# A change to a kernel

A Trainium2 kernel in raw Bass. Each change is traced through the code before it is run; then its result is given, and at the end why.

## The inputs

The reference program's inputs, by name, type and shape:

~~~text
L0_attn_x: float32 [1, 2048, 256]
L0_attn_Wq: float32 [256, 2048]
L0_attn_Wk: float32 [256, 2048]
L0_attn_Wv: float32 [256, 2048]
L0_attn_Wa: float32 [256, 2048]
L0_attn_ba: float32 [2048]
L0_attn_Wb: float32 [256, 16]
L0_attn_bb: float32 [16]
L0_attn_Wg: float32 [256, 2048]
L0_attn_Wo: float32 [2048, 256]
L0_attn_qconv_w: float32 [2048, 4]
L0_attn_qconv_b: float32 [2048]
L0_attn_kconv_w: float32 [2048, 4]
L0_attn_kconv_b: float32 [2048]
L0_attn_vconv_w: float32 [2048, 4]
L0_attn_vconv_b: float32 [2048]
L0_attn_ln_g: float32 [128]
L0_attn_ln_b: float32 [128]
L0_ffn_gate_w: float32 [8, 256]
L0_ffn_gate_bias: float32 [8]
L0_ffn_shared_gw: float32 [704, 256]
L0_ffn_shared_dw: float32 [256, 352]
L0_ffn_up_w: float32 [8, 352, 256]
L0_ffn_down_w: float32 [8, 256, 176]
~~~

## The kernel

This version passes the check below. Parts that the changes do not touch are left out, as marked.

~~~python
import concourse.bass as bass
from concourse import mybir
from contextlib import ExitStack
FP32 = mybir.dt.float32
ALU = mybir.AluOpType
ACT = mybir.ActivationFunctionType
AXIS = mybir.AxisListType
T, HID = 2048, 256
H, D = 16, 128
TAPS = 4
E, TOPK = 8, 2
HE, HS = 176, 352
EPS = 1e-5
SCALE = float(D) ** -0.5
KT = HID // 128
# ... lines 16 to 26 left out
C = 64
R = 4
J = C // R
NCH = T // C
HC = H * C
HJ = H * J
# ... lines 33 to 40 left out
class Count:
    def __init__(self, sem, per, unit=1, ahead=0):
        self.sem, self.per, self.unit, self.ahead = sem, per, unit, ahead
    def at(self, turn, k):
        return turn * (self.per * self.unit) + (self.ahead * self.per + k) * self.unit
    def start(self, eng):
        if self.ahead:
            eng.sem_inc(self.sem, self.ahead * self.per * self.unit)
def normalize_rows(nc, dve, act_wait, done, x, xc, sq, stat, n, base, signal_var):
    mean, ssq, var = stat[:, 0:n], stat[:, n:2 * n], stat[:, 2 * n:3 * n]
# ... lines 51 to 62 left out
def project_inputs(nc, ident, x_d, wb_d, bb_d, wpack_d, scr, nbeta_d):
    ctx = ExitStack()
    with ctx:
        sb = lambda name, shape: ctx.enter_context(nc.sbuf_tensor(name, shape, FP32))
        sem = lambda name: ctx.enter_context(nc.semaphore(name))
# ... lines 68 to 90 left out
        TURNS = H // 2
# ... lines 92 to 213 left out
        def _(act):
# ... lines 215 to 230 left out
            with act.Fori(0, TURNS) as t:
                for s in range(2):
                    act.wait_ge(w_ld[s].sem, w_ld[s].at(t, 1))
                    act.wait_ge(st_qkv[s].sem, st_qkv[s].at(t, 0))
                    for i in range(NTA + 1):
# ... lines 236 to 257 left out
                        for p in range(2):
                            act.wait_ge(ag_full[p].sem, ag_full[p].at(t, s * NTA + i + 1))
                            bias = w[:, s, WCOLS + CCOLS - 1:WCOLS + CCOLS] if p == 0 else 0.0
                            t0, t1 = tile_span(i)
# ... lines 262 to 266 left out
        def _(pe):
# ... lines 268 to 289 left out
            with pe.Fori(0, TURNS) as t:
                for s in range(2):
                    pe.wait_ge(w_ld[s].sem, w_ld[s].at(t, 1))
                    wp = w[:, s, 0:WCOLS].rearrange("p (j k c) -> p j k c", j=WPROJ, k=KT)
                    for i in range(NTA):
                        n = s * NTA + i
                        t0, t1 = tile_span(i)
# ... lines 297 to 303 left out
                        for p in range(2):
                            pe.wait_ge(ag_free[p].sem, ag_free[p].at(t, n))
                            for kt in range(KT):
                                last = nc.tensor.matmul(psAG[p][:, 0:t1 - t0], wp[:, A_ + p, kt, :],
                                                        xT[:, kt, HALO + t0:HALO + t1],
                                                        start=kt == 0, stop=kt == KT - 1)
                            last.then_inc(ag_full[p].sem, 1)
# ... lines 311 to 328 stand in the diff
    if g == NCH:
# ... lines 330 to 336 stand in the diff
JOBS = [(g, *job) for g in range(-1, NCH + 2) for job in chunk_jobs(g)]
OUT_ROWS = [((0, 0, 2),), ((1, 1, 2),), ((2, 2, 2),), ((3, 3, 1), (0, 2, 1)), ((1, 3, 1), (0, 3, 1))]
RING = 5
PAIRS = 6
# ... lines 341 to 359 left out
def recurrence(nc, ident, scr, nbeta_d, wo_d, lng_d, lnb_d, att_d):
    ctx = ExitStack()
    with ctx:
        sb = lambda name, shape: ctx.enter_context(nc.sbuf_tensor("B_" + name, shape, FP32))
        sem = lambda name: ctx.enter_context(nc.semaphore("B_" + name))
        wo = sb("wo", [128, H, HID])
# ... lines 366 to 370 left out
        source = sb("source", [128, 2 * R])
        KQ = sb("KQ", [128, 2, 3, H, C])
        A = sb("A", [128, 2, H, C])
        C0, G = sb("C0", [128, H, C]), sb("G", [128, H, C])
        ones = sb("ones", [128, 1])
        HC2 = C // 2
        HJ2 = H * J // 2
        X = sb("X", [128, PAIRS, HJ2])
        RR = sb("RR", [128, H, J])
# ... lines 380 to 386 stand in the diff
        WT = sb("WT", [128, J, H, R])
        WE = sb("WE", [128, H, C])
        WC = WE[:].rearrange("p h c -> p (h c)")
# ... lines 390 to 396 stand in the diff
        O, SQ = sb("O", [128, H, C]), sb("SQ", [128, H, C])
        sdev, rdev = sb("sdev", [128, 8]), sb("rdev", [128, 8])
        OG = sb("OG", [128, H, 2 * C])
# ... lines 400 to 407 left out
        for n, job in enumerate(JOBS):
            seen[n % RING] += 1
            place[job] = (n % RING, seen[n % RING])
        full = [sem(f"bank{b}_full") for b in range(RING)]
        cl, wol = Count(sem("const_ld"), 2, 16), Count(sem("wo_ld"), 1, 16)
        NCONST, NZERO = 40, 4
        const, zeros = Count(sem("const"), NCONST), Count(sem("zeros"), NZERO)
# ... lines 415 to 424 stand in the diff
        cont = Count(sem("contact_copied"), 8)
        ap = Count(sem("leaf_terms"), J)
        ws = Count(sem("w_solved"), J, 1, 1)
        wt = Count(sem("w_decayed"), J)
# ... lines 429 to 432 left out
        kl, kc = Count(sem("leaf_keys"), 2), Count(sem("block_keys"), 3)
# ... lines 434 to 436 left out
        prc = Count(sem("p_rest_copied"), JM // 2, 1, 1)
# ... lines 438 to 447 stand in the diff
                eng.wait_ge(c.sem, c.at(index, k))
        def loaded(eng, what, g):
            wait(eng, ld[what][g % 2], g // 2, 1)
        def masked(n):
            return {0: (bd, 1), 1: (bd, 2), 2: (bda, 1), 3: (bda, 2), 4: (bd, 3), 5: (bd, 4)}[n]
        def taken(g, kind, *rest):
# ... lines 454 to 473 stand in the diff
            eng.wait_ge(full[b], k)
            return ring[b]
        FQ = SQ[:].rearrange("p h c -> p (h c)")
# ... lines 477 to 485 stand in the diff
        @block.sync
        def _(sp):
# ... lines 488 to 490 left out
            def load(what, s, at):
                dst = {"K": KQ[:, s, 0], "KB": KQ[:, s, 1], "Q": KQ[:, s, 2], "A": A[:, s], "C0": C0[:], "G": G[:]}[what]
                count = {"C0": ldc, "G": ldg}.get(what) or ld[what][s]
                sp.dma_start(dst, scr[scratch[what]][:, :, bass.ds(at, C)]).then_inc(count.sem, 16)
# ... lines 495 to 499 left out
            sp.dma_start(wo[:], wo_d).then_inc(wol.sem, 16)
            def store(u):
                wait(sp, am, u, 1)
                sp.dma_start(att_d[(u + 1) * (2 * C):(u + 2) * (2 * C), :], att[:]).then_inc(ast.sem, 16)
            for g in range(NCH):
                at, n = (g + 1) * C, (g + 1) % 2
                if g + 1 < NCH:
                    wait(sp, ktok, g, 0)
# ... lines 508 to 524 stand in the diff
            for what in ("K", "KB", "A", "Q"):
                loaded(sp, what, NCH - 2)
                loaded(sp, what, NCH - 1)
            wait(sp, ldc, NCH, 0)
            wait(sp, ldg, NCH, 0)
        @block.gpsimd
        def _(pool):
# ... lines 532 to 583 left out
            def decayed_w(o):
                w, a, x = by_row(W[:]), by_row(A[:, o % 2]), as_rows(WX[:])
                wait(pool, ws, o + 1, 0)
                wait(pool, oc, o - 1, 2)
                tt(x[:, 1:6:2], a[:, 1:4], w[:, 0:3], ALU.mult).then_inc(awm.sem, 1)
                wait(pool, awm, o, 1)
# ... lines 590 to 607 stand in the diff
                gl = Gs[p][:, :, b >> p:(b >> p) + 1].to_broadcast([128, H, n])
                wait(pool, gb, 2 * g + b // 8, 3)
                for which in range(2):
# ... lines 611 to 614 left out
                    dst = Q[:, g % 2, :, r0:r0 + n] if which else P[:, :, r0:r0 + n]
                    tt(dst, dst, gl, ALU.mult).then_inc(psc.sem, 1)
            def scale_left(g, j):
# ... lines 618 to 621 left out
                gr = Gs[p][:, :, (r0 // R) >> p].unsqueeze(1).unsqueeze(3).to_broadcast([128, n // R, H, R])
                dst = WT[:, (r0 - n) // R:r0 // R]
# ... lines 624 to 647 stand in the diff
            dve.wait_ge(const.sem, NCONST)
            nc.vector.tensor_reduce(source[:], ident[:].rearrange("p (l h r) -> p l r h", l=2, h=H), AXIS.X, ALU.add)\
# ... lines 650 to 657 left out
            def decays(i):
                h, g = i % 2, i // 2
                s = g % 2
# ... lines 661 to 667 stand in the diff
                J2 = J // 2
                rr = RR[:, :, J2 * h:J2 * (h + 1)]
                tt(rr, ar[:, 1], ar[:, 2], ALU.mult).then_inc(dec.sem, 1)
                tt(fr[:, 1], ar[:, 0], ar[:, 1], ALU.mult).then_inc(dec.sem, 1)
                tt(br[:, 1], ar[:, 2], ar[:, 3], ALU.mult).then_inc(dec.sem, 1)
                wait(dve, dec, i, 1)
                tt(br[:, 0], rr, ar[:, 3], ALU.mult).then_inc(dec.sem, 1)
                wait(dve, dec, i, 2)
                tt(fr[:, 2], fr[:, 1], ar[:, 2], ALU.mult).then_inc(dec.sem, 1)
                wait(dve, dec, i, 5)
# ... lines 678 to 731 stand in the diff
                wait(dve, wxc, o, 1)
                wait(dve, awm, o, (2, 2, 1, 3, 3)[n])
                ps = take_bank(dve, o + 1, "qk", n)
                x = WX[:, 2 * n:2 * n + 2]
                tt(x, ps[:].rearrange("p (n c) -> p n c", n=2), x, ALU.mult).then_inc(yv.sem, 1)
            def invert(o):
                wait(dve, sd, o, 1)
                nc.vector.reciprocal(rdev[:], sdev[:]).then_inc(rd.sem, 1)
            def norm(o):
                for i in range(2):
                    ps = take_bank(dve, o + 1, "rstd", i)
                    x = O[:, 8 * i:8 * (i + 1), :]
                    tt(x, x, ps[:].rearrange("p (h c) -> p h c", h=8), ALU.mult).then_inc(on.sem, 1)
            def att_sum(u):
                ps = take_bank(dve, 2 * u + 3, "wo", 1)
                wait(dve, atc, u, 1)
                tt(att[:], att[:], ps[:, 0:HID], ALU.add).then_inc(am.sem, 1)
# ... lines 749 to 753 left out
            def scale_leaf(g, j, which):
# ... lines 755 to 762 left out
                dst = Q[:, g % 2, :, r0:r0 + R] if which else P[:, :, r0:r0 + R]
# ... lines 764 to 776 left out
            def chunk(g):
                here, nxt = 2 * g + 1, 2 * g + 2
                more = g + 1 < NCH
                for j in range(J):
# ... lines 781 to 797 left out
                    nc.vector.tensor_reduce(W[:, :, lf], eq, AXIS.X, ALU.add).then_inc(ws.sem, 1)
                    wait(dve, ws, g, j + 1)
# ... lines 800 to 804 left out
                    if j % 2 == 0:
                        scale_leaf(g, j, 0)
# ... lines 807 to 857 stand in the diff
            row_pairs(0)
            for part in (1, 2, 3):
                leaf_solution(0, part)
            mask_gram(-1, 0)
# ... lines 862 to 869 left out
        def _(act):
            copy = lambda out, in_: nc.scalar.activation(out, in_, ACT.Copy)
# ... lines 872 to 876 left out
            nc.scalar.activation(nlng[:], lng[:], ACT.Copy, scale=-1.0).then_inc(nlg.sem, 1)
            def decay_copies(i):
# ... lines 879 to 885 stand in the diff
                copy(leafwise(B[:], h)[:, 2], ar[:, 3]).then_inc(dcp.sem, 1)
            def leaf_keys(i):
                h, g = i % 2, i // 2
                loaded(act, "K", g)
                if h:
                    wait(act, ow, g, 2)
                    wait(act, bd, g, 1)
                else:
                    wait(act, ow, g - 1, 4)
                    wait(act, bd, g - 1, 3)
                c0 = HC2 * h
                copy(KL[:], KQ[:, g % 2, 0][:, :, c0:c0 + HC2].rearrange("p h (j r) -> p j h r", r=R)).then_inc(kl.sem, 1)
            def block_keys(i):
                h, g = i % 2, i // 2
                kx, c0 = KQ[:, g % 2, 0], HC2 * h
                if h:
                    wait(act, bd, g, 2)
                else:
                    wait(act, bd, g, 0)
                    wait(act, bda, g, 0)
                copy(KC[:, 0].rearrange("p (h t) -> p h t", h=H), kx[:, :, c0:c0 + 16]).then_inc(kc.sem, 1)
                if h == 0:
                    copy(KC[:, 1:3].rearrange("p n (h t) -> p (n h) t", t=32), kx[:, :, 0:32]).then_inc(kc.sem, 1)
            def leaf_diagonals(i):
                h, g = i % 2, i // 2
                n, x = NC[:, h], slice(HC2 * h, HC2 * (h + 1))
                by_leaf = lambda ap: ap.rearrange("p h (j r) -> p h j r", r=R)
                wait(act, dec, i, DEC)
                wait(act, ldc, g, 1)
                wait(act, ws, g - 1, 8 * h + 8)
# ... lines 916 to 930 stand in the diff
                    copy(dst, ps[:].rearrange("p (h q t) -> p q h t", h=4, q=2)[:, q]).then_inc(cont.sem, 1)
            def mask_gram_act(g, i):
                ps = take_bank(act, g, "gram", i)
                v = lambda ap: ap.rearrange("p (n m c) -> p n m c", n=4, m=4)
                for m in range(4):
                    last = nc.scalar.activation(v(BD[:, i, :])[:, :, m], v(ps[:])[:, :, m], ACT.Copy,
                                                scale=masks[:, 2, 32 * m:32 * m + 1])
                last.then_inc(bda.sem, 1)
            def rest_copy(g, j):
# ... lines 940 to 943 left out
                copy(P[:, :, r0 + R:r0 + n], m[:, :, R:n]).then_inc(prc.sem, 1)
            def state_copy(g, i):
                ps = take_bank(act, g, "update", i)
                wait(act, stg, g, 4)
                copy(ST[:, i % 2 + 8 * (i // 2):8 * (i // 2) + 8:2, :], ps[:].rearrange("p (h v) -> p h v", h=4))\
                    .then_inc(stu.sem, 1)
            def w_rows_copy(o):
# ... lines 951 to 959 stand in the diff
            def deviation(o):
                ps = take_bank(act, o + 1, "var", 0)
                wait(act, rd, o - 1, 1)
                nc.scalar.activation(sdev[:], ps[:, 0:8], ACT.Sqrt, bias=eps[:, 0:1]).then_inc(sd.sem, 1)
            def affine(o):
                wait(act, on, o, 2)
                wait(act, nlg, 0, 1)
                nc.scalar.activation(O[:], O[:], ACT.Identity, scale=nlng[:, 0:1], bias=lnb[:, 0:1]).then_inc(aff.sem, 1)
# ... lines 968 to 973 left out
            def chunk(g):
                more = g + 1 < NCH
                contact_copy(g, 0)
                contact_copy(g, 1)
                for j in range(J):
                    if j and j % 2 == 0:
                        rest_copy(g, j - 1)
                    if j < JM:
# ... lines 982 to 992 left out
                        copy(WL[:, 0:w_], psT[:, 0:w_]).then_inc(wl.sem, 1)
                    if j == 13:
                        wait(act, wsc, g, 6)
                        wait(act, wsc0, g, 6)
                        copy(w_end(0, 12), w_leaves(0, 12)).then_inc(wec.sem, 1)
                    if j == 0:
                        leaf_keys(2 * g + 1)
# ... lines 1000 to 1027 stand in the diff
                        elif j == 7:
                            centered_copy(g - 1, 1)
                        elif j == 8:
# ... lines 1031 to 1037 left out
                wait(act, wt, g, J)
                wait(act, wsc, g, JM // 2)
                wait(act, wsc0, g, JM // 2 + 1)
                copy(w_end(12, J), w_leaves(12, J)).then_inc(wec.sem, 1)
                for i in range(2):
                    wait(act, wtp, g, i + 1)
                    wait(act, stu, g, 0)
                    copy(WTOK[:, 4 * i:4 * i + 4, :].rearrange("p n c -> p (n c)"), psM[:, 512 * i:512 * (i + 1)]).then_inc(wtok.sem, 1)
                w_rows_copy(g)
                for i in range(4):
                    state_copy(g, i)
# ... lines 1049 to 1054 stand in the diff
                chunk(g)
            o = NCH - 1
# ... lines 1057 to 1063 left out
        def _(pe):
            mm = nc.tensor.matmul
# ... lines 1066 to 1068 left out
            def shared_job(g, job):
                kind, n = job[0], job[-1]
# ... lines 1071 to 1080 left out
                elif kind == "own":
# ... lines 1082 to 1086 left out
                    for m in range(2):
                        i = 2 * n + m
                        r0 = HC2 * h + 2 * R * i
                        last = mm(ps[:, 256 * m:256 * (m + 1)], KL[:, 2 * i:2 * i + 2].rearrange("p l h r -> p (l h r)"),
# ... lines 1091 to 1110 stand in the diff
                    loaded(pe, "KB", gi)
                    loaded(pe, "Q", gi)
# ... lines 1113 to 1116 left out
                    for (j, i), (bank, col) in grams.items():
# ... lines 1118 to 1122 left out
                        rs = 128
# ... lines 1124 to 1134 left out
                elif kind == "decay":
                    wait(pe, g4, g, 1)
                    for m in range(4):
# ... lines 1138 to 1144 stand in the diff
                    if n == 0:
                        last = mm(ps[:, HJ:2 * HJ], center[:], WX[:, 1], start=False, stop=True)
                    else:
                        mm(ps[:], center[:], WX[:, 3:6:2], start=False, stop=False)
# ... lines 1149 to 1155 left out
                elif kind == "rstd":
                    wait(pe, rd, g - 1, 1)
                    for m in range(4):
                        i = 4 * n + m
                        last = nc.tensor.transpose(ps[:, 128 * m:128 * (m + 1)],
# ... lines 1161 to 1167 stand in the diff
                elif kind == "update":
                    wait(pe, stg, g, 4)
                    mm(ps[:], ident[:], ST[:, n % 2 + 8 * (n // 2):8 * (n // 2) + 8:2, :], start=True, stop=False)
                    return ps, filled
                last.then_inc(filled, 1)
            def update(g, n, ps, filled):
                wait(pe, wtok, g, n // 2 + 1)
                wait(pe, ktok, g, 2)
# ... lines 1176 to 1180 left out
            def chunk(g):
                s = g % 2
# ... lines 1183 to 1190 stand in the diff
                        tiles, hp = (1, H) if p == 0 else (1 << (p - 1), 128 // n)
                        rs = hp * n
# ... lines 1193 to 1204 left out
                        if p == 0:
                            wait(pe, ow, g, 2 if j < 8 else 4)
# ... lines 1207 to 1213 left out
                        for q in range(2):
                            if q:
# ... lines 1216 to 1222 stand in the diff
                                          BD[0:rs, bank, col + rs * q:col + rs * (q + 1)], start=q == 1,
                                          stop=q == 1 or i == tiles - 1)
# ... lines 1225 to 1227 left out
                wait(pe, ap, g, J)
# ... lines 1229 to 1244 left out
def feed_forward(nc, ident, x_d, att_d, gate_d, gbias_d, wg_d, wu_d, wd_d, out_d):
    ctx = ExitStack()
    with ctx:
        sb = lambda name, shape: ctx.enter_context(nc.sbuf_tensor("C_" + name, shape, FP32))
        sem = lambda name: ctx.enter_context(nc.semaphore("C_" + name))
        NT = TF // 128
        wg, wu = sb("wg", [128, KT, HROWS]), sb("wu", [128, KT, HROWS])
        wd = sb("wd", [128, MT, HID])
        gate, gbias = sb("gate", [128, KT, E]), sb("gbias", [128, E])
# ... lines 1254 to 1256 left out
        x, at = sb("x", [128, 2, NT, HID]), sb("at", [128, 2, NT, HID])
# ... lines 1258 to 1261 left out
        key, pick, tmp, wsel = [sb(n, [128, NT, E]) for n in ("key", "pick", "tmp", "wsel")]
# ... lines 1263 to 1274 left out
        x1m, ln, var = Count(sem("x1_made"), 1), Count(sem("ln"), 6), Count(sem("var"), 1)
        sd, xnm = Count(sem("std"), 1), Count(sem("xn_made"), 1)
# ... lines 1277 to 1286 left out
        def wait(eng, c, index, k):
            eng.wait_ge(c.sem, c.at(index, k))
# ... lines 1289 to 1369 left out
                def step(ins):
                    n[0] += 1
                    ins.then_inc(rt.sem, 1)
                    wait(dve, rt, i, n[0])
# ... lines 1374 to 1539 left out
~~~

## The check

Each version is built for the chip and then run in the instruction-level simulator with its race detector on. The run must end, and the outputs must be finite and agree with the reference within bounds. A version can fail by a data race, a semaphore race, a deadlock, NaN or inf, wrong values, a read of memory that it has not written, or a refusal by the build. The simulator fills memory that was never written with NaN and refuses most reads of bytes that still belong to an earlier tile.

## Change 1, to the kernel above

~~~diff
--- before.py
+++ after.py
@@ -311,18 +311,23 @@
                     pe.wait_ge(ag_full[1].sem, ag_full[1].at(t, (s + 1) * NTA))
                     pe.sem_inc(w_used[s].sem, 1)
 def leaf_jobs(g, j):
-    out = {0: [("qk", 0), ("qk", 1)], 1: [("qk", 2)], 2: [("qk", 3)], 4: [("qk", 4)], 5: [("oc", 0)], 6: [("oc", 1)],
-           9: [("var", 0)], 11: [("rstd", 0), ("rstd", 1)]}
-    here = {1: [("own", 1, 0), ("own", 1, 1)], 2: [("gram", 1)], 3: [("kk", 1, 0), ("kk", 1, 1)], 7: [("gram", 4)],
-            8: [("gram", 5), ("decay", 0), ("decay", 1)], 10: [("decay", 2), ("decay", 3)],
-            11: [("ktok", 0), ("ktok", 1)], 13: [("update", 0)], 14: [("update", i) for i in (1, 2, 3)]}
-    nxt = {10: [("own", 0, 0), ("own", 0, 1)], 12: [("kk", 0, 0), ("kk", 0, 1)], 13: [("gram", 0)]}
-    wo = {7: [("wo", 0)], 11: [("wo", 1)]}
-    jobs = list(nxt.get(j, [])) if g + 1 < NCH else []
-    jobs += out.get(j, []) if g and j == 11 else []
-    jobs += here.get(j, [])
-    jobs += out.get(j, []) if g and j != 11 else []
-    return jobs + (wo.get(j, []) if g % 2 and g >= 3 else [])
+    first, last, out, wo = g == 0, g + 1 == NCH, g > 0, g % 2 and g >= 3
+    jobs = {0: [("own", 1, 0), ("own", 1, 1)],
+            1: out and [("qk", 0), ("qk", 1)],
+            2: [("kk", 1, 0), ("kk", 1, 1), ("gram", 1)],
+            3: out and [("qk", 2), ("qk", 3)],
+            4: (out and [("qk", 4)] or []) + [("gram", 3)],
+            5: out and [("oc", 0)],
+            6: out and [("oc", 1)],
+            7: [("gram", 4)] + (wo and [("wo", 0)] or []),
+            8: [("gram", 5), ("decay", 0), ("decay", 1)],
+            9: ([] if last else [("own", 0, 0), ("own", 0, 1)]) + (out and [("var", 0)] or []),
+            10: [("decay", 2), ("decay", 3), ("ktok", 0), ("ktok", 1)],
+            11: ([] if last else [("kk", 0, 0), ("kk", 0, 1)]) + (out and [("rstd", 0), ("rstd", 1)] or []),
+            12: ([] if last else [("gram", 0)]) + [("update", 0)],
+            13: [("update", 1)] + (wo and [("wo", 1)] or []),
+            14: [("update", 2), ("update", 3)]}
+    return jobs.get(j) or []
 def chunk_jobs(g):
     if g < 0:
         return [("own", 0, 0), ("own", 0, 1), ("kk", 0, 0), ("kk", 0, 1), ("gram", 0)]
@@ -330,7 +335,7 @@
         return [("qk", n) for n in range(5)] + [("oc", 0), ("oc", 1), ("var", 0), ("rstd", 0), ("rstd", 1)]
     if g > NCH:
         return [("wo", 0), ("wo", 1)]
-    jobs = [("contact", i) for i in range(4)] + [("gram", i) for i in (2, 3)]
+    jobs = [("contact", i) for i in range(4)] + [("gram", 2)]
     for j in range(J):
         jobs += leaf_jobs(g, j)
     return jobs
@@ -380,7 +385,7 @@
         F, B = sb("F", [128, 2, H, C]), sb("B", [128, H, C])
         Gs = [None] + [sb(f"G{i}", [128, H, J >> i]) for i in range(1, 5)]
         NC = sb("NC", [128, 2, H, J // 2, R * (R + 1)])
-        TMP = sb("TMP", [128, H, J // 2, 6])
+        TMP = sb("TMP", [128, HJ2, 6])
         ST = sb("ST", [128, H, 128])
         P, Q = sb("P", [128, H, C]), sb("Q", [128, 2, H, C])
         W = sb("W", [128, H, C])
@@ -390,7 +395,8 @@
         KL = sb("KL", [128, J // 2, H, R])
         KC = sb("KC", [128, 3, 256])
         BD = sb("BD", [128, 6, 512])
-        OWN = sb("OWN", [128, 2, J // 2, 2, H, 2 * R])
+        OWN = sb("OWN", [128, J // 2, 2, H, 2 * R])
+        KS, QS = sb("KS", [128, 2 * R, H * J // 4]), sb("QS", [128, 2, 2 * R, H, J // 2])
         KTOK, WTOK = sb("KTOK", [128, 8, 128]), sb("WTOK", [128, 8, 128])
         WL = sb("WL", [128, 512])
         WX = sb("WX", [128, 10, H * J])
@@ -415,10 +421,11 @@
         ld = {x: [Count(sem(f"ld_{x}{s}"), 1, 16) for s in range(2)] for x in ("K", "KB", "Q", "A")}
         ldc, ldg = Count(sem("ld_C0"), 1, 16), Count(sem("ld_G"), 1, 16)
         ow = Count(sem("own_grams_masked"), 4)
+        ks, qs = Count(sem("k_rows_sorted"), 1), Count(sem("q_rows_sorted"), 1)
         dec, dcp = Count(sem("decays"), DEC), Count(sem("decay_copies"), 2)
         gb, nc0 = Count(sem("block_decays"), 3), Count(sem("leaf_diagonals"), 3)
         g4 = Count(sem("g4"), 1)
-        nl, nlc = Count(sem("nl"), 2), Count(sem("nl_copy"), 1)
+        nl, nlc = Count(sem("nl"), 3), Count(sem("nl_copy"), 2)
         ncs = Count(sem("leaf_solutions"), NCS)
         bd, bda = Count(sem("grams_masked"), 4), Count(sem("grams_masked_act"), 2)
         ktok, wtok, wtp = Count(sem("ktok"), 2, 1, 1), Count(sem("wtok"), 2), Count(sem("wtok_ps"), 2)
@@ -438,10 +445,10 @@
         mq = Count(sem("q_merged"), JM, 1, 1)
         stg, stu = Count(sem("state_decayed"), 4), Count(sem("state_updated"), 4, 1, 1)
         awm, wxc = Count(sem("decayed_w"), 3), Count(sem("w_rows_copied"), 1)
-        yv, fq = Count(sem("y_terms"), 5), Count(sem("fq_made"), 1)
+        yv, fq = Count(sem("y_terms"), 5), Count(sem("fq_made"), 2)
         oc, sqd = Count(sem("o_centered"), 2), Count(sem("o_squared"), 1)
         sd, rd, on = Count(sem("sdev"), 1), Count(sem("rdev"), 1), Count(sem("o_normed"), 2)
-        aff, nlg, og = Count(sem("o_affine"), 1), Count(sem("negative_gain"), 1), Count(sem("o_gated"), 1)
+        aff, nlg, og = Count(sem("o_affine"), 1), Count(sem("negative_gain"), 1), Count(sem("o_gated"), 4)
         atc, am, ast = Count(sem("att_first_half"), 1), Count(sem("att_made"), 1), Count(sem("att_st"), 1, 16)
         def wait(eng, c, index, k):
             if c.at(index, k) > 0:
@@ -454,20 +461,21 @@
             n = rest[-1]
             if kind == "kk":
                 i = g * 2 + (1 if rest[0] else 2)
-                return (nl, i, 2) if n else (nlc, i, 1)
+                return (nlc, i, n + 1), (nl, i, 2 + n)
             if kind == "own":
-                return ow, g + 1 - rest[0], 2 * rest[0] + n + 1
+                return (ow, g + 1 - rest[0], 2 * rest[0] + n + 1),
             if kind == "gram":
-                return masked(n)[0], g + (n == 0), masked(n)[1]
+                return (masked(n)[0], g + (n == 0), masked(n)[1]),
             if kind == "wo":
-                return am if n else atc, (g - 3) // 2, 1
+                return (am if n else atc, (g - 3) // 2, 1),
             return {"contact": (cont, g, n + 5), "ktok": (ktok, g, n + 1), "decay": (stg, g, n + 1),
                     "update": (stu, g, n + 1), "qk": (yv, g - 1, n + 1), "oc": (oc, g - 1, n + 1),
-                    "var": (sd, g - 1, 1), "rstd": (on, g - 1, n + 1)}[kind]
+                    "var": (sd, g - 1, 1), "rstd": (on, g - 1, n + 1)}[kind],
         def open_bank(pe, *job):
             n = JOBS.index(job)
             if n >= RING:
-                wait(pe, *taken(*JOBS[n - RING]))
+                for use in taken(*JOBS[n - RING]):
+                    wait(pe, *use)
             return ring[n % RING], full[n % RING]
         def take_bank(eng, *job):
             b, k = place[job]
@@ -477,9 +485,9 @@
         def leaf_decay(g):
             return F[:, g % 2].rearrange("p h (j r) -> p h j r", r=R)[:, :, :, R - 1]
         def by_row(ap):
-            return ap.rearrange("p h (j r) -> p r h j", r=R)
+            return ap.rearrange("p h (n l r) -> p r l h n", l=2, r=R)
         def as_rows(ap):
-            return ap.rearrange("p n (h j) -> p n h j", h=H)
+            return ap.rearrange("p k (l h n) -> p k l h n", l=2, h=H)
         def leafwise(ap, h):
             return ap[:, :, HC2 * h:HC2 * (h + 1)].rearrange("p h (j r) -> p r h j", r=R)
         block = ctx.enter_context(nc.Block())
@@ -508,17 +516,17 @@
                     for what in ("K", "KB", "Q"):
                         load(what, n, at)
                     wait(sp, awm, g - 1, 3)
-                    wait(sp, nl, 2 * g - 1, 2)
+                    wait(sp, nl, 2 * g - 1, 3)
                     load("A", n, at)
                 if g:
-                    wait(sp, og, g - 2, 1)
+                    wait(sp, og, g - 2, 4)
                     load("G", 0, (g - 1) * C)
                 if g + 1 < NCH:
                     wait(sp, nc0, 2 * g + 1, 3)
                     load("C0", n, at)
                 if g % 2 and g >= 3:
                     store((g - 3) // 2)
-            wait(sp, og, NCH - 2, 1)
+            wait(sp, og, NCH - 2, 4)
             load("G", 0, T - C)
             store(NCH // 2 - 1)
             wait(sp, ast, NCH // 2, 0)
@@ -590,18 +598,19 @@
                 tt(x[:, 7:9], a[:, 2:4], x[:, 1:4:2], ALU.mult).then_inc(awm.sem, 1)
                 wait(pool, awm, o, 2)
                 tt(x[:, 9], a[:, 3], x[:, 7], ALU.mult).then_inc(awm.sem, 1)
-            def decayed_q(o):
-                leaves = lambda ap: ap.rearrange("p h (j r) -> p h j r", r=R)
+            def decayed_q(o, n):
+                r = slice(2 * n, 2 * n + 2)
                 wait(pool, mq, o + 1, 0)
                 wait(pool, sd, o - 1, 1)
-                tt(FQ.rearrange("p (r h j) -> p h j r", r=R, h=H), leaves(Q[:, o % 2]), leaves(F[:, o % 2]), ALU.mult)\
-                    .then_inc(fq.sem, 1)
-            def gate(o):
+                tt(FQ.rearrange("p (r l h n) -> p r l h n", r=R, l=2, h=H)[:, r], by_row(Q[:, o % 2])[:, r],
+                   by_row(F[:, o % 2])[:, r], ALU.mult).then_inc(fq.sem, 1)
+            def gate(o, n):
                 wait(pool, aff, o, 1)
                 wait(pool, ldg, o, 1)
                 if o % 2 == 0:
                     wait(pool, am, o // 2 - 1, 1)
-                tt(OG[:, :, C * (o % 2):C * (o % 2 + 1)], O[:], G[:], ALU.mult).then_inc(og.sem, 1)
+                h = slice(4 * n, 4 * n + 4)
+                tt(OG[:, h, C * (o % 2):C * (o % 2 + 1)], O[:, h], G[:, h], ALU.mult).then_inc(og.sem, 1)
             def scale_right(g, j):
                 p, n, r0 = merge_of(j)
                 b = (r0 - n) // R
@@ -624,24 +633,30 @@
                 tt(dst, dst, gr, ALU.mult).then_inc(wsc.sem, 1)
             block_decays(0)
             for g in range(NCH):
+                gates = lambda *parts: [gate(g - 2, n) for n in parts if g >= 2]
                 scale_right(g, 1)
+                gates(0)
                 scale_left(g, 1)
-                if g >= 2:
-                    gate(g - 2)
+                gates(1)
                 scale_right(g, 3)
+                gates(2)
                 scale_left(g, 3)
+                gates(3)
                 block_decays(2 * g + 1)
-                if g:
-                    decayed_q(g - 1)
                 for j in (5, 7, 9, 11, 13):
+                    if g and j < 9:
+                        decayed_q(g - 1, (j - 5) // 2)
                     scale_right(g, j)
                     scale_left(g, j)
                 if g + 1 < NCH:
                     block_decays(2 * g + 2)
                 decayed_w(g)
-            gate(NCH - 2)
-            decayed_q(NCH - 1)
-            gate(NCH - 1)
+            for n in range(4):
+                gate(NCH - 2, n)
+            for n in range(2):
+                decayed_q(NCH - 1, n)
+            for n in range(4):
+                gate(NCH - 1, n)
         @block.vector
         def _(dve):
             tt = nc.vector.tensor_tensor
@@ -661,7 +676,7 @@
                 loaded(dve, "A", g)
                 wait(dve, dcp, i, 2)
                 wait(dve, wt, g - 1, 8 * h + 8)
-                wait(dve, fq, g - 2, 1)
+                wait(dve, fq, g - 2, 2)
                 wait(dve, gb, i - 4, 1)
                 wait(dve, nc0, i - 4, 1)
                 ar, fr, br = leafwise(A[:, s], h), leafwise(F[:, s], h), leafwise(B[:], h)
@@ -678,54 +693,62 @@
                 tt(fr[:, 3], fr[:, 2], ar[:, 3], ALU.mult).then_inc(dec.sem, 1)
             def row_pairs(i):
                 h, g = i % 2, i // 2
-                J2 = J // 2
-                xr, ar = as_rows(X[:]), leafwise(A[:, g % 2], h)
+                x = slice(HC2 * h, HC2 * (h + 1))
+                xr, ar = as_rows(X[:]), by_row(A[:, g % 2, :, x])
+                rr = RR[:, :, J // 2 * h:J // 2 * (h + 1)].rearrange("p h (n l) -> p l h n", l=2)
                 wait(dve, dec, i, 1)
                 loaded(dve, "A", g)
-                ps = take_bank(dve, g if h else g - 1, "kk", h, 1)
-                pr = ps[:, 0:3 * HJ2].rearrange("p (n h j) -> p n h j", n=3, h=H)
-                tt(xr[:, 4], pr[:, 1], RR[:, :, J2 * h:J2 * (h + 1)], ALU.mult).then_inc(nl.sem, 1)
-                tt(xr[:, 3::2], pr[:, 0::2], ar[:, 1:3], ALU.mult).then_inc(nl.sem, 1)
+                rows = lambda ps: as_rows(ps[:, 0:3 * HJ2].rearrange("p (k x) -> p k x", k=3))
+                wait(dve, nlc, i, 1)
+                ps = rows(take_bank(dve, g if h else g - 1, "kk", h, 0))
+                tt(xr[:, 3], ps[:, 1], ar[:, 1], ALU.mult).then_inc(nl.sem, 1)
+                tt(xr[:, 4], ps[:, 2], rr, ALU.mult).then_inc(nl.sem, 1)
+                wait(dve, nlc, i, 2)
+                ps = rows(take_bank(dve, g if h else g - 1, "kk", h, 1))
+                tt(xr[:, 5], ps[:, 1], ar[:, 2], ALU.mult).then_inc(nl.sem, 1)
             def leaf_solution(i, part):
                 h = i % 2
-                xr, n = as_rows(X[:]), NC[:, h]
+                n = NC[:, h].rearrange("p h (n l) c -> p l h n c", l=2)
+                xr, tmp = as_rows(X[:]), TMP[:].rearrange("p (l h n) c -> p l h n c", l=2, h=H)
                 def row(t_, a, b):
-                    return n[:, :, :, 5 * t_ + a:5 * t_ + b]
+                    return n[:, :, :, :, 5 * t_ + a:5 * t_ + b]
                 def coef(k, cols):
-                    return xr[:, k].unsqueeze(3).to_broadcast([128, H, J // 2, cols])
+                    return xr[:, k].unsqueeze(4).to_broadcast([128, 2, H, J // 4, cols])
                 def step(k, need, out, in0, in1, op):
                     if need > 2:
                         wait(dve, ncs, i, need - 2)
                     tt(out, in0, in1, op).then_inc(ncs.sem, 1)
                 if part == 1:
                     wait(dve, nc0, i, 3)
-                    wait(dve, nlc, i, 1)
-                    wait(dve, nl, i, 2)
+                    wait(dve, nlc, i, 2)
+                    wait(dve, nl, i, 3)
                     step(3, 1, row(1, 1, 2), coef(0, 1), row(0, 1, 2), ALU.mult)
-                    step(4, 2, TMP[:, :, :, 0:1], coef(0, 1), row(0, 0, 1), ALU.mult)
-                    step(5, 4, row(1, 0, 1), row(1, 0, 1), TMP[:, :, :, 0:1], ALU.add)
-                    step(6, 0, TMP[:, :, :, 1:3], coef(3, 2), row(0, 0, 2), ALU.mult)
+                    step(4, 2, tmp[:, :, :, :, 0:1], coef(0, 1), row(0, 0, 1), ALU.mult)
+                    step(5, 4, row(1, 0, 1), row(1, 0, 1), tmp[:, :, :, :, 0:1], ALU.add)
+                    step(6, 0, tmp[:, :, :, :, 1:3], coef(3, 2), row(0, 0, 2), ALU.mult)
                     step(7, 0, row(2, 1, 3), coef(1, 2), row(1, 1, 3), ALU.mult)
                 elif part == 2:
-                    step(8, 7, TMP[:, :, :, 0:1], coef(1, 1), row(1, 0, 1), ALU.mult)
-                    step(9, 8, row(2, 0, 1), row(2, 0, 1), TMP[:, :, :, 0:1], ALU.add)
-                    step(10, 9, row(2, 0, 2), row(2, 0, 2), TMP[:, :, :, 1:3], ALU.add)
+                    step(8, 7, tmp[:, :, :, :, 0:1], coef(1, 1), row(1, 0, 1), ALU.mult)
+                    step(9, 8, row(2, 0, 1), row(2, 0, 1), tmp[:, :, :, :, 0:1], ALU.add)
+                    step(10, 9, row(2, 0, 2), row(2, 0, 2), tmp[:, :, :, :, 1:3], ALU.add)
                     step(11, 10, row(3, 1, 4), coef(2, 3), row(2, 1, 4), ALU.mult)
-                    step(12, 0, TMP[:, :, :, 0:1], coef(2, 1), row(2, 0, 1), ALU.mult)
+                    step(12, 0, tmp[:, :, :, :, 0:1], coef(2, 1), row(2, 0, 1), ALU.mult)
                 else:
-                    step(13, 12, row(3, 0, 1), row(3, 0, 1), TMP[:, :, :, 0:1], ALU.add)
-                    step(14, 0, TMP[:, :, :, 3:6], coef(5, 3), row(1, 0, 3), ALU.mult)
-                    step(15, 14, row(3, 0, 3), row(3, 0, 3), TMP[:, :, :, 3:6], ALU.add)
-                    step(16, 0, TMP[:, :, :, 1:3], coef(4, 2), row(0, 0, 2), ALU.mult)
-                    step(17, 16, row(3, 0, 2), row(3, 0, 2), TMP[:, :, :, 1:3], ALU.add)
+                    step(13, 12, row(3, 0, 1), row(3, 0, 1), tmp[:, :, :, :, 0:1], ALU.add)
+                    step(14, 0, tmp[:, :, :, :, 3:6], coef(5, 3), row(1, 0, 3), ALU.mult)
+                    step(15, 14, row(3, 0, 3), row(3, 0, 3), tmp[:, :, :, :, 3:6], ALU.add)
+                    step(16, 0, tmp[:, :, :, :, 1:3], coef(4, 2), row(0, 0, 2), ALU.mult)
+                    step(17, 16, row(3, 0, 2), row(3, 0, 2), tmp[:, :, :, :, 1:3], ALU.add)
             def mask_gram(g, i):
                 ps = take_bank(dve, g, "gram", i)
                 v = lambda ap: ap.rearrange("p (n c) -> p n c", n=4)
                 m = masks[:, {0: 0, 1: 1, 4: 0, 5: 1}[i], :].unsqueeze(1).to_broadcast([128, 4, 128])
                 tt(v(BD[:, i, :]), v(ps[:]), m, ALU.mult).then_inc(bd.sem, 1)
             def mask_own(g, h, i):
+                wait(dve, ks, 2 * (g - 1) + h, 1)
+                wait(dve, qs, 2 * (g - 1) + h, 1)
                 ps = take_bank(dve, g if h else g - 1, "own", h, i)
-                dst = OWN[:, g % 2, 4 * h + 2 * i:4 * h + 2 * i + 2].rearrange("p n q h t -> p n (q h t)")
+                dst = OWN[:, 4 * h + 2 * i:4 * h + 2 * i + 2].rearrange("p n q h t -> p n (q h t)")
                 m = causal[:].rearrange("p q c -> p (q c)").unsqueeze(1).to_broadcast([128, 2, 256])
                 tt(dst, ps[:].rearrange("p (n c) -> p n c", n=2), m, ALU.mult).then_inc(ow.sem, 1)
             def y_terms(o, n):
@@ -807,51 +830,50 @@
                         if j:
                             scale_leaf(g, j, 1)
                     if j == 1:
-                        decays(here)
-                    elif j == 2:
                         mask_own(g, 1, 0)
                         mask_own(g, 1, 1)
+                        decays(here)
+                    elif j == 2 and g:
+                        y_terms(g - 1, 0)
+                        y_terms(g - 1, 1)
                     elif j == 3:
+                        row_pairs(here)
                         mask_gram(g, 1)
-                    elif j == 4:
-                        row_pairs(here)
-                        leaf_solution(here, 1)
-                    elif j == 5:
-                        leaf_solution(here, 2)
-                    elif j == 6:
-                        leaf_solution(here, 3)
+                    elif j in (4, 5, 6):
+                        if g:
+                            y_terms(g - 1, j - 2)
+                        leaf_solution(here, j - 3)
                     elif j == 8:
                         mask_gram(g, 4)
                     elif j == 9:
                         mask_gram(g, 5)
+                        if more:
+                            decays(nxt)
                     elif j == 10:
+                        if more:
+                            mask_own(g + 1, 0, 0)
+                            mask_own(g + 1, 0, 1)
                         decay_state(g, 0)
                         decay_state(g, 1)
-                    elif j == 11 and more:
-                        mask_own(g + 1, 0, 0)
-                        mask_own(g + 1, 0, 1)
-                    elif j == 13 and more:
-                        decays(nxt)
-                        row_pairs(nxt)
-                    elif j == 15 and more:
-                        mask_gram(g, 0)
-                    if g and j in (1, 2, 3, 5):
-                        for n in {1: (0, 1), 2: (2,), 3: (3,), 5: (4,)}[j]:
-                            y_terms(g - 1, n)
-                    if j == 11:
+                        if g:
+                            invert(g - 1)
+                    elif j == 11:
                         decay_state(g, 2)
                         decay_state(g, 3)
-                    if g and j == 10:
-                        invert(g - 1)
-                    if g and j == 12:
-                        norm(g - 1)
-                    if j == 12 and g % 2 and g >= 3:
-                        att_sum((g - 3) // 2)
+                    elif j == 12:
+                        if more:
+                            row_pairs(nxt)
+                        if g:
+                            norm(g - 1)
+                    elif j >= 13:
+                        if more:
+                            leaf_solution(nxt, j - 12)
+                        if j == 13 and more:
+                            mask_gram(g, 0)
+                        if j == 14 and g % 2 and g >= 3:
+                            att_sum((g - 3) // 2)
                     if j < JM:
                         scale_leaf_w(g, j)
-                if more:
-                    for part in (1, 2, 3):
-                        leaf_solution(nxt, part)
             decays(0)
             for i in range(2):
                 mask_own(0, 0, i)
@@ -879,7 +901,7 @@
                 h, g = i % 2, i // 2
                 loaded(act, "A", g)
                 wait(act, wt, g - 1, 8 * h + 8)
-                wait(act, fq, g - 2, 1)
+                wait(act, fq, g - 2, 2)
                 wait(act, nc0, i - 4, 1)
                 ar = leafwise(A[:, g % 2], h)
                 copy(leafwise(F[:, g % 2], h)[:, 0], ar[:, 0]).then_inc(dcp.sem, 1)
@@ -916,15 +938,26 @@
                 copy(n[:, :, :, 1], ones[:].unsqueeze(2).to_broadcast([128, H, J // 2])).then_inc(nc0.sem, 1)
                 copy(n[:, :, :, 7::6], by_leaf(F[:, g % 2, :, x])[:, :, :, 0:3]).then_inc(nc0.sem, 1)
                 copy(n[:, :, :, 0::5], by_leaf(C0[:, :, x])).then_inc(nc0.sem, 1)
+            def sort_own(i):
+                h, g = i % 2, i // 2
+                pairs = OWN[:, 4 * h:4 * h + 4]
+                wait(act, ow, g, 2 * h + 2)
+                wait(act, nl, i - 1, 3)
+                wait(act, nlc, i - 1, 2)
+                copy(KS[:].rearrange("p t (h n) -> p t h n", h=H), pairs[:, :, 0].rearrange("p n h t -> p t h n")).then_inc(ks.sem, 1)
+                wait(act, yv, g - 2, 5)
+                copy(QS[:, g % 2, :, :, 4 * h:4 * h + 4], pairs[:, :, 1].rearrange("p n h t -> p t h n")).then_inc(qs.sem, 1)
             def pairs_copy(i):
                 h, g = i % 2, i // 2
+                wait(act, ncs, i, 0)
                 ps = take_bank(act, g if h else g - 1, "kk", h, 0)
-                wait(act, ncs, i, 0)
-                copy(X[:, 0:3, :].rearrange("p n c -> p (n c)"), ps[:, 0:3 * HJ2]).then_inc(nlc.sem, 1)
+                copy(X[:, 0, :], ps[:, 0:HJ2]).then_inc(nlc.sem, 1)
+                ps = take_bank(act, g if h else g - 1, "kk", h, 1)
+                copy(X[:, 1:3, :], ps[:, 0:4 * HJ2].rearrange("p (k x) -> p k x", k=4)[:, 0:3:2]).then_inc(nlc.sem, 1)
             def contact_copy(g, q):
                 wait(act, ap, g, 0)
                 wait(act, mq, g, 0)
-                wait(act, fq, g - 2, 1) if q else wait(act, ws, g, 0)
+                wait(act, fq, g - 2, 2) if q else wait(act, ws, g, 0)
                 for i in range(4):
                     ps = take_bank(act, g, "contact", i)
                     dst = (P[:], Q[:, g % 2])[q][:, 4 * i:4 * i + 4, :]
@@ -951,9 +984,9 @@
                 wait(act, ws, o + 1, 0)
                 copy(as_rows(WX[:])[:, 0:7:2], by_row(W[:])).then_inc(wxc.sem, 1)
             def centered_copy(o, n):
-                wait(act, og, o - 1, 1)
+                wait(act, og, o - 1, 4)
                 ps = take_bank(act, o + 1, "oc", n)
-                copy(by_row(O[:])[:, 2 * n:2 * n + 2], ps[:].rearrange("p (r h j) -> p r h j", r=2, h=H)).then_inc(oc.sem, 1)
+                copy(by_row(O[:])[:, 2 * n:2 * n + 2], as_rows(ps[:].rearrange("p (r x) -> p r x", r=2))).then_inc(oc.sem, 1)
             def squares(o):
                 wait(act, oc, o, 2)
                 nc.scalar.activation(SQ[:], O[:], ACT.Square).then_inc(sqd.sem, 1)
@@ -1000,28 +1033,30 @@
                         decay_copies(2 * g + 1)
                         mask_gram_act(g, 2)
                     elif j == 1:
-                        mask_gram_act(g, 3)
+                        sort_own(2 * g + 1)
                     elif j == 2:
                         leaf_diagonals(2 * g + 1)
                     elif j == 3:
                         pairs_copy(2 * g + 1)
                     elif j == 4:
                         block_keys(2 * g + 1)
-                    elif j == 9 and more:
+                    elif j == 5:
+                        mask_gram_act(g, 3)
+                    elif j == 8 and more:
+                        decay_copies(2 * g + 2)
                         leaf_keys(2 * g + 2)
                     elif j == 10 and more:
-                        decay_copies(2 * g + 2)
-                    elif j == 12:
+                        sort_own(2 * g + 2)
+                    elif j == 11:
                         for i in range(2):
                             ps = take_bank(act, g, "ktok", i)
                             wait(act, stu, g, 0)
                             copy(KTOK[:, 4 * i:4 * i + 4, :].rearrange("p n c -> p (n c)"), ps[:]).then_inc(ktok.sem, 1)
                         if more:
-                            block_keys(2 * g + 2)
-                    elif j == 13 and more:
+                            leaf_diagonals(2 * g + 2)
+                    elif j == 12 and more:
                         pairs_copy(2 * g + 2)
-                    elif j == 14 and more:
-                        leaf_diagonals(2 * g + 2)
+                        block_keys(2 * g + 2)
                     if g:
                         if j == 6:
                             centered_copy(g - 1, 0)
@@ -1049,6 +1084,7 @@
             decay_copies(0)
             leaf_keys(0)
             block_keys(0)
+            sort_own(0)
             leaf_diagonals(0)
             pairs_copy(0)
             for g in range(NCH):
@@ -1091,20 +1127,17 @@
                                   KQ[:, gi % 2, 1:3, :, r0:r0 + 2 * R], start=True, stop=True)
                 elif kind in ("kk", "qk"):
                     if kind == "qk":
-                        o, pairs, width = g - 1, slice(0, 8), HJ
-                        runs = OUT_ROWS[n]
+                        wait(pe, qs, 2 * (g - 1) + 1, 1)
+                        rows, width, runs = QS[:, (g - 1) % 2].rearrange("p t h n -> p t (h n)"), HJ, OUT_ROWS[n]
                     else:
-                        h = job[1]
-                        o, pairs, width = g if h else g + 1, slice(4 * h, 4 * h + 4), HJ2
-                        wait(pe, ow, o, 2 * h + 2)
-                        runs = (((0, 1, 1), (1, 2, 1), (2, 3, 1)), ((0, 2, 2), (1, 3, 1)))[n]
-                    grams_own = OWN[:, o % 2, pairs, 1 if kind == "qk" else 0].rearrange("p n h t -> p t h n")
+                        wait(pe, ks, 2 * g + (1 if job[1] else 2), 1)
+                        rows, width, runs = KS[:], HJ2, (((0, 1, 3),), ((1, 2, 2), (2, 3, 1)))[n]
                     at = 0
                     for r, t0, m in runs:
-                        dst = ps[:, at * width:(at + m) * width].rearrange("p (t h j) -> p t h j", t=m, h=H)
+                        dst = ps[:, at * width:(at + m) * width].rearrange("p (t l x) -> p t l x", t=m, l=2)
                         for leaf in range(2):
-                            last = mm(dst[:, :, :, leaf::2], source[:, R * leaf + r:R * leaf + r + 1].to_broadcast([128, 128]),
-                                      grams_own[:, R * leaf + t0:R * leaf + t0 + m], start=True, stop=True)
+                            last = mm(dst[:, :, leaf], source[:, R * leaf + r:R * leaf + r + 1].to_broadcast([128, 128]),
+                                      rows[:, R * leaf + t0:R * leaf + t0 + m], start=True, stop=True)
                         at += m
                 elif kind == "gram":
                     gi = g if n else g + 1
@@ -1138,7 +1171,7 @@
                         last = nc.tensor.transpose(ps[:, 128 * m:128 * (m + 1)],
                                                    Gs[4][:, 4 * n + m, :].to_broadcast([128, 128]), ident[:])
                 elif kind == "oc":
-                    wait(pe, fq, g - 1, 1)
+                    wait(pe, fq, g - 1, n + 1)
                     wait(pe, yv, g - 1, 5 if n else 2)
                     mm(ps[:], center[:], FQ[:, 512 * n:512 * (n + 1)], start=True, stop=False)
                     mm(ps[:], center[:], WX[:, 4 * n:4 * n + 3:2], start=False, stop=False)
@@ -1161,7 +1194,7 @@
                                                    rdev[:, i:i + 1].to_broadcast([128, 128]), ident[:])
                 elif kind == "wo":
                     wait(pe, wol, 0, 1)
-                    wait(pe, og, g - 2, 1)
+                    wait(pe, og, g - 2, 4)
                     for i in range(H // 2):
                         h = H // 2 * n + i
                         last = mm(ps[:, 0:HID], OG[:, h, :], wo[:, h, :], start=i == 0, stop=i == H // 2 - 1)
@@ -1183,8 +1216,7 @@
                 opened = {}
                 for i in range(4):
                     shared_job(g, ("contact", i))
-                for i in (2, 3):
-                    shared_job(g, ("gram", i))
+                shared_job(g, ("gram", 2))
                 for j in range(J):
                     if j < JM:
                         p, n, r0 = merge_of(j)
@@ -1216,7 +1248,7 @@
                                 wait(pe, mq, g, j)
                             if p == 0:
                                 last = mm(psM[:, 512 * q:512 * q + rs], WL[0:rs, 0:128],
-                                          OWN[0:rs, s, j // 2, q, :, R:2 * R], start=q == 1, stop=True)
+                                          OWN[0:rs, j // 2, q, :, R:2 * R], start=q == 1, stop=True)
                             for i in range(tiles if p else 0):
                                 bank, col = grams[j, i]
                                 last = mm(psM[:, 512 * q + rs * i:512 * q + rs * (i + 1)], WL[0:rs, 128 * i:128 * (i + 1)],
~~~

### Trace

**Step 1. Hunks in order.**
- `leaf_jobs`, `chunk_jobs`: new order of jobs over the ring of 5 banks; gram 3 moves to leaf 4.
- Buffers: `TMP` flattened; `OWN` loses its two slots; `KS`, `QS` added.
- Semaphores: `ks`, `qs` added; `nl` 3, `nlc` 2, `fq` 2, `og` 4 per turn.
- `taken` returns a tuple of waits; `by_row`, `as_rows` take the order (l h n).
- sync: the new totals of `nl` and `og`.
- gpsimd: `decayed_q` in halves, `gate` in quarters, interleaved.
- vector: `row_pairs`, `leaf_solution`, `mask_own`, `chunk`.
- scalar: `sort_own`, `pairs_copy`, `centered_copy`, `chunk`.
- tensor: kk/qk read `KS`/`QS`; oc waits `n + 1`; the p==0 merge reads the single `OWN`.

**Step 2. Single `OWN`.** `mask_own(g + 1, 0, i)` at leaf 10 overwrites pairs 0..3. Who may still read them? `sort_own(2g)` reads them, and `wait(dve, ks, 2 * (g - 1) + h, 1)` with g+1 gives 2g+1, the count after `sort_own(2g)`; `qs` likewise. The p==0 merges read `OWN[.., j // 2, ..]`, pairs 0..3 up to j=6. The own job is queued at leaf 9, after them. The Trainium skill's TensorE page has matmuls start and complete in program order, so the bank's `full` count covers those reads. For h=1 at leaf 1 the counts are 2g, covering `sort_own(2g-1)`; the merges of leaves 8..14 precede own(1) of the next chunk. At g=0 the targets are -1 and 0, skipped by `if c.at(index, k) > 0`. No overwrite is left open.

**Step 3. `KS` and `QS`.** `KS` has one slot. `sort_own(i)` waits `nl` at 3i and `nlc` at 2i, so both kk banks of i-1 have been consumed and their matmuls are over. `QS[:, g % 2]` was last read by qk for o=g-2; `yv, g - 2, 5` covers all five. Readers: kk waits `ks` 2g+2 for h=1 and 2g+3 for the next chunk, qk waits `qs` 2g. For g=-1, kk waits `ks` 1, from `sort_own(0)` in the prologue. Each read follows its write.

**Step 4. Are the kk columns the same products?** Bank 0 now holds (0,1),(0,2),(0,3); bank 1 holds (1,2),(1,3),(2,3). `X[0]` gets (0,1); `X[1:3]` takes positions 0 and 2, (1,2),(2,3); `xr[:, 3]` = (0,2)·ar1, `xr[:, 4]` = (0,3)·rr, `xr[:, 5]` = (1,3)·ar2. Formerly rows 0..2 were (0,1),(1,2),(2,3) and 3..5 were (0,2),(0,3),(1,3), with the same factors. In `0:4 * HJ2` the fourth 128 columns are sliced away by `0:3:2`, so nothing unwritten is read.

**Step 5. Layout.** dst is `(t l x)`, x=(h n): 64 columns for kk, 128 for qk; `as_rows` reads (l h n) with n=4 and 8. Leaf 2n+l matches `"p h (n l) c"` in `leaf_solution` and `"(n l r)"` in `by_row`. `FQ`, `WX` and the oc bank share the order, and `centered_copy` undoes it. These agree.

**Step 6. Are the five-dimensional patterns legal?** The Trainium skill names three 3-D patterns for a tensor-tensor layout. In `row`, l steps 20, n 40, h 160=4·40, so h and n merge: l, (h n), c, three free dims. `tmp` is contiguous over l h n; `coef` is one run plus a zero step. `by_row(A)`: n steps 8, eight of them make h's 64; r, l, (h n). In `row_pairs` the half slice (4·8=32, not 64) prevents merging, but r is indexed away, leaving l, h, n. `sort_own` has t, h, n. Everything reduces to three, though whether the builder merges is not printed.

**Step 7. One bank, two readers.** ACT and DVE both read each kk bank. A simultaneous access would be a PSUM collision. `row_pairs` waits `nlc, i, 1` before bank 0 and `nlc, i, 2` before bank 1, so ACT has finished. Reopening waits for `nlc` n+1 and `nl` 2+n: 2 covers both DVE reads of bank 0, 3 that of bank 1. `X[3:6]` is rewritten after `nlc`, which follows `ncs, i, 0`, so the earlier solution steps are over.

**Step 8. Earlier `decays(nxt)` (13 to 9).** It overwrites half 0 of `B`, and F's slot (g+1)%2. Waits: `wt` (g, 8), leaves 0..7 decayed; `fq` (g-1, 2); `gb`, `nc0`. `decayed_q(g-1, 1)` is queued before `scale_right(g, 7)`, so `fq` does not depend on leaf 9. `leaf_diagonals(2g+2)` at ACT 11 waits `dec` from leaf 9 and `ws` for leaves 0..7 of `NC[:, 0]`.

**Step 9. gram 3 later.** `block_keys` with h=1 at ACT 4 writes only `KC[:, 0]`. Gram 3's operand lines are left out; its mask in 32-column blocks points to `KC[:, 1:3]`. That part is next written with h=0 after `bda, g + 1, 0`, which counts gram 3. `mask_gram_act` order stays 2, 3, so `masked` counts hold. PE merge waits on the bank are left out.

**Step 10. Ring by hand, middle odd chunk.** own10 needs contact 0, own11 c1, qk0 c2, qk1 c3, kk10 gram 2, kk11 own10 (DVE 1), gram 1 own11, qk2 qk0 (DVE 2), qk4 kk10 (leaf 3), gram 3 kk11, oc1 qk2 (DVE 4), gram 4 qk3 (DVE 5), wo0 qk4 (DVE 6), decay 0 oc0 (ACT 6), own00 gram 4 (DVE 8), var gram 5 (DVE 9), decay 2 decay 0 (DVE 10), ktok own0 (DVE 10), kk00 var's `sd`, update 0 kk00 (ACT 12, DVE 12), wo1 rstd 0 (DVE 12), update 3 gram 0 (DVE 13). DVE takes own00 before decay 0, but all these are already open, so no cycle there.

**Step 11. Same-leaf waits.** update 0 at PE 12 needs `pairs_copy` at ACT 12, after ACT's `WL` copy; own(1) at PE 0 likewise needs `leaf_keys` at ACT 0. Does PE queue the job before the transpose that copy needs? The placement of leaf jobs is left out. If the transpose comes first there is no cycle, and both uses fit that order.

**Step 12. First and last chunks.** At g=0 the `out` entries are False and `jobs.get(j) or []` gives lists. update 0 then needs ktok 0. At g=31 no next jobs exist; update 2 needs rstd 0, update 3 rstd 1. Pool's tail gives `gate(30)`, `decayed_q(31)`, `gate(31)`; sync waits `og` (30, 4).

**Step 13. `gate` and `fq` parts.** `centered_copy` waits `og` 4, wo waits `og` 4, and `contact_copy` waits `fq` 2. oc n waits n+1, each covering its own 512 columns. Partial counts are single-engine increments.

**Step 14. Space.** OWN 16384 to 8192 bytes, KS 2048, QS 8192: net +2048 bytes per partition. The total cannot be formed.

**Step 15. Weighing.** No printed fault was found. The riskiest access is the rewrite of the single-slot `OWN`, closed by the `ks`/`qs` waits and the own bank's `full`. The remaining doubt is leaf-job placement and dimension merging. A pass is forecast.

Verdict before the run: it passes the check (chance of passing: 77 in 100).

### Result

The version passed the check. It also gave the right result on a Trainium2 chip.

## Why change 1 passed

A near version failed with a data race:

~~~text
PsumBankConflict: PSUM bank conflict (core 0): Activation READ(B_ring2) and the earlier DVE READ(B_ring2) both use PSUM bank 2, partitions 0-31, and nothing orders them: the earlier instruction is DVE instruction #746 and engine Activation is only synchronized with DVE instructions through #744.
Prior Instruction I-5215 : DVE TensorTensor out=[dt.float32@B_X_set+512:[[768, 128], [1, 128]]] in=[dt.float32@B_ring2_set+256:[[512, 128], [1, 128]], dt.float32@B_RR_set:[[256, 128], [1, 2], [16, 16], [2, 4]]] op=AluOpType.mult  update:S[B_nl]++1
[cut]
~~~

From that version to this one:

~~~diff
--- before.py
+++ after.py
@@ -700,7 +700,9 @@
                 loaded(dve, "A", g)
                 rows = lambda ps: as_rows(ps[:, 0:3 * HJ2].rearrange("p (k x) -> p k x", k=3))
+                wait(dve, nlc, i, 1)
                 ps = rows(take_bank(dve, g if h else g - 1, "kk", h, 0))
                 tt(xr[:, 3], ps[:, 1], ar[:, 1], ALU.mult).then_inc(nl.sem, 1)
                 tt(xr[:, 4], ps[:, 2], rr, ALU.mult).then_inc(nl.sem, 1)
+                wait(dve, nlc, i, 2)
                 ps = rows(take_bank(dve, g if h else g - 1, "kk", h, 1))
                 tt(xr[:, 5], ps[:, 1], ar[:, 2], ALU.mult).then_inc(nl.sem, 1)
~~~

The place most easily broken is the pair of kk banks. In the kernel before the change each had one reader: `pairs_copy` on Activation took job 0 and `row_pairs` on DVE job 1. The change sorts the products by row, so both engines read both banks, and `full` only tells each that the matmuls are done; it does not order the two readers.

The near version lacked `wait(dve, nlc, i, 1)` and `wait(dve, nlc, i, 2)`. Its message names the DVE multiply writing `B_X_set+512`, which is `xr[:, 4]` (4·128), from `B_ring2_set+256`, position 2 of the first bank, by `RR`. The Activation instruction is cut, but it is likely the `copy(X[:, 0, :], ps[:, 0:HJ2])` of the same turn. With the waits, each DVE read follows Activation's copy out of that bank.

The deciding rule is the message's: two engines using one PSUM bank and partitions need an order, even for two reads. The Trainium skill's PSUM page says the same and reports `PSUM_COLLISION` on trn2 for a ScalarE read against a VectorE read. Reopening is covered by `return (nlc, i, n + 1), (nl, i, 2 + n)`. The missing second wait alone was not run.

The trace in hindsight. The deciding step is 7: it found both readers and quoted the `nlc` waits that separate them. Its final step ranked the `OWN` rewrite as the riskiest access, while the near version broke at the kk banks.

Step 6 left open whether dimensions merge; the message prints the `X` row as one run of 128 and `RR` with three free dims, and the build accepted the rest. Steps 9 and 11 rested on left-out lines: gram 3's operands and the placement of leaf jobs. The pass shows no deadlock or race there in the simulator, and the chip run gave the right result.

To carry over. When a change lets a second engine read a PSUM bank that one engine alone used to read, check for a semaphore wait between the two readers; each having waited for the matmul does not order them.
